# A change to a kernel

A Trainium2 kernel in raw Bass. Each change is traced through the code before it is run; then its result is given, and at the end why.

## The inputs

From the reference program:

~~~python
kernel_name = 'mk_lm_tower_d1_tok_ids512_r4_6a2ec4'
~~~

The reference program's inputs, by name, type and shape:

~~~text
x: int32 [8, 256]
L0_tok_W: float32 [128, 50257]
L0_tok_b: float32 [128]
L0_attn_Lambda_re: float32 [64]
L0_attn_Lambda_im: float32 [64]
L0_attn_B: float32 [64, 128, 2]
L0_attn_C: float32 [128, 64, 2]
L0_attn_D: float32 [128]
L0_attn_log_step: float32 [64, 1]
L0_ffn_router_w: float32 [8, 128]
L0_ffn_router_b: float32 [8]
L0_ffn_fc1_w: float32 [8, 512, 128]
L0_ffn_fc1_b: float32 [8, 512]
L0_ffn_fc2_w: float32 [8, 128, 256]
L0_ffn_fc2_b: float32 [8, 128]
~~~

## The kernel

This version passes the check below. Parts that the changes do not touch are left out, as marked.

~~~python
from contextlib import ExitStack
import numpy as np
import concourse.bass as bass
from concourse import mybir
F32 = mybir.dt.float32
BF16 = mybir.dt.bfloat16
I32 = mybir.dt.int32
U32 = mybir.dt.uint32
ALU = mybir.AluOpType
ACT = mybir.ActivationFunctionType
AX = mybir.AxisListType
P = 128
D = 128
SEQ = 256
NT = 16
GT = 4
NG = NT // GT
GW = GT * P
TOKENS = NT * P
NE = 8
# ... lines 21 to 27 stand in the diff
NTILES = TOKENS * K // P + NE - 1
SKIP = 1 << 20
EPS = 1e-5
MAGIC = 1.5 * 2.0 ** 23
# ... lines 32 to 39 left out
TWO_PI_3 = 2 * PI - TWO_PI_1 - TWO_PI_2
EXP_TAYLOR = [1 / 5040, 1 / 720, 1 / 120, 1 / 24, 1 / 6, 1 / 2, 1.0, 1.0]
# ... lines 42 to 51 stand in the diff
        def bank(name, shape=(P, 512), dt=F32):
            return ctx.enter_context(nc.psum_tensor(name, list(shape), dt))
        def sem(name):
            return ctx.enter_context(nc.semaphore(name))
        sorted_rows = nc.dram_tensor("sorted_rows", [SORTED, ROW], F32)
        results = nc.dram_tensor("results", [K * TOKENS, D], F32)
# ... lines 58 to 61 left out
        bm = sb("bm", [P, 2, D])
        cm = sb("cm", [P, 2, D])
        rw_sb = sb("rw_sb", [P, NE])
# ... lines 65 to 71 stand in the diff
        bias3 = sb("bias3", [3, NE * WE], BF16)
        ones3 = sb("ones3", [3, P], BF16)
# ... lines 74 to 83 stand in the diff
        pad = sb("pad", [P, ROW])
        col = sb("col", [P, 40])
# ... lines 86 to 114 left out
        rows = sb("rows", [P, K, NT, ROW])
        xnT = sb("xnT", [P, GW])
        top8 = sb("top8", [P, GT, 8])
        arg8 = sb("arg8", [P, GT, 8], U32)
        pick = sb("pick", [P, K, GT, NE], BF16)
        picks = sb("picks", [P, NE])
# ... lines 121 to 143 stand in the diff
        ysb = [sb(f"ysb{i}", [P, D]) for i in range(NTILES)]
        yres = sb("yres", [P, K, NT, D])
        ysum = sb("ysum", [P, GW])
        banks = [bank(f"bank{i}") for i in range(8)]
        ps_uT, ps_v, ps_vs = banks[0:3]
        ps_y = banks[3:5]
        ps_xT = banks[5:7]
# ... lines 151 to 163 stand in the diff
        s_frac = sem("s_frac"); s_trig = sem("s_trig"); s_radius = sem("s_radius"); s_decay = sem("s_decay")
        s_bbar = sem("s_bbar"); s_bbarTp = sem("s_bbarTp"); s_bbarT = sem("s_bbarT"); s_cmat = sem("s_cmat")
        s_split = sem("s_split"); s_biasp = sem("s_biasp"); s_bias = sem("s_bias")
        s_n1 = sem("s_n1"); s_un = sem("s_un"); s_uTp = sem("s_uTp"); s_uT = sem("s_uT")
# ... lines 168 to 177 stand in the diff
        s_gt = sem("s_gt"); s_gw = sem("s_gw")
        s_ys = sem("s_ys")
        s_yl = [sem(f"s_yl{g}") for g in range(NG)]; s_fin = sem("s_fin"); s_out = sem("s_out")
# ... lines 181 to 185 left out
        def _(sp):
            sp.dma_start(tok_sb[:, :], tok).then_inc(s_tok, 16)
            sp.dma_start(prm[:, :], prm_in).then_inc(s_prm, 16)
            sp.dma_start(bm[:, :, :], b_mat).then_inc(s_bc, 16)
            sp.dma_start(cm[:, :, :], c_mat).then_inc(s_bc, 16)
# ... lines 191 to 198 stand in the diff
            sp.wait_ge(s_gath[NG - 1], 16 * GT)
            for e in range(NE):
                sp.wait_ge(s_bu, e + 1)
                sp.dma_start(w_sb[:, e * WE:(e + 1) * WE], w_all[:, e * WE:(e + 1) * WE]).then_inc(s_w, 16)
                if e == 3:
                    sp.wait_ge(s_biasp, 1)
                    for k in range(3):
                        sp.dma_start(bias3[k:k + 1, :].rearrange("o (e c) -> o e c", e=NE)[:, :, 0:D],
                                     bias_p[:, k, :]).then_inc(s_bias, 16)
            def tile_row(i):
# ... lines 209 to 220 stand in the diff
            for g in range(0, NG, 2):
                sp.wait_ge(s_fin, g + 1)
                sp.dma_start(group_rows(out_rows, g * GW), res[:, GT * g:GT * g + GT, :]).then_inc(s_out, 16)
            sp.wait_ge(s_out, 16 * NG)
        @block.gpsimd
        def _(pool):
            gp = nc.gpsimd
            def gather(g):
                for j in range(GT):
                    t = GT * g + j
                    gp.indirect_dma_start(res[:, t, :], None, emb_table,
                                          bass.IndirectOffsetOnAxis(ap=tok_sb[:, t:t + 1], axis=0)
                                          ).then_inc(s_gath[g], 16)
            gp.iota(ktab[:, :], [[1, SEQ + 1]], base=0, channel_multiplier=0,
# ... lines 235 to 241 stand in the diff
            pool.wait_ge(s_tok, 16)
            gather(0)
            gather(1)
            gp.memset(ones_b[:, :], 1.0).then_inc(s_pool, 1)
            gp.iota(iota_e[:, :, :], [[0, GT], [1, NE]], base=0, channel_multiplier=0,
                    allow_small_or_imprecise_dtypes=True).then_inc(s_pool, 1)
            gp.iota(seen[:, 0, :], [[REGION // P, NE]], base=1, channel_multiplier=0,
                    allow_small_or_imprecise_dtypes=True).then_inc(s_pool, 1)
            gp.memset(one_row[:, :], 1.0).then_inc(s_pool, 1)
# ... lines 251 to 270 stand in the diff
            gp.memset(pad[:, D:D + 1].bitcast(I32), SKIP).then_inc(s_const, 1)
            gp.memset(ones3[:, :], 1.0).then_inc(s_ones3, 1)
            pool.wait_ge(s_const, 3)
            pool.wait_ge(s_b2, 16)
            gp.tensor_copy(bias_p[:, 0, :], bias_f[:, :]).then_inc(s_split, 1)
            pool.wait_ge(s_split, 1)
            gp.tensor_tensor(bias_r[:, :], bias_f[:, :], bias_p[:, 0, :], ALU.subtract).then_inc(s_split, 1)
            pool.wait_ge(s_split, 2)
            gp.tensor_copy(bias_p[:, 1, :], bias_r[:, :]).then_inc(s_split, 1)
            pool.wait_ge(s_split, 3)
# ... lines 281 to 287 stand in the diff
                for j in range(GT):
                    for k in range(K):
# ... lines 290 to 305 stand in the diff
            n = [0]
            def begin(ins):
                ins.then_inc(s_dve, 1)
                n[0] += 1
            def settle():
                dve.wait_ge(s_dve, n[0])
            def step(ins):
                begin(ins)
                settle()
# ... lines 315 to 442 left out
            def add_gelu(g):
                for h in range(2):
                    dve.wait_ge(s_gel, 2 * g + h + 1)
                    t = GT * g + 2 * h
                    e = res[:, t:t + 2, :].rearrange("p j d -> p (j d)")
                    step(v.tensor_tensor(e, e, gel[:, h * SEQ:(h + 1) * SEQ], ALU.add))
                    for j in range(2 * h, 2 * h + 2):
                        begin(v.bn_stats(stats[:, j, :], res[:, GT * g + j, :]))
                settle()
                if g >= 2:
                    dve.wait_ge(s_xn, GT * (g - 1))
                scalars(1, g, s_n2)
# ... lines 455 to 474 left out
            def find_slots(g):
                dve.wait_ge(s_pos, g + 1)
                step(v.tensor_tensor(ptmp[:, :, :, :],
                                     ps_pos[:, None, :].to_broadcast([P, K, GT * NE])
                                     .rearrange("p k (j e) -> p k j e", e=NE),
                                     pick[:, :, :, :], ALU.mult))
                with nc.allow_low_precision(reason="row numbers are exact integers"):
# ... lines 482 to 487 stand in the diff
            radius_and_inverse()
            input_matrix()
# ... lines 490 to 497 left out
            find_slots(0)
            add_gelu(1)
# ... lines 500 to 575 stand in the diff
                if g >= 1:
                    dve.wait_ge(s_fin, g)
# ... lines 578 to 582 left out
        def _(act):
# ... lines 584 to 591 left out
            def normed_u(g):
                act.wait_ge(s_n1, 2 * g + 2)
                for j in range(GT):
                    if g >= 1:
                        act.wait_ge(s_uTp, g)
                    a.activation(un[:, j, :], res[:, GT * g + j, :], ACT.Identity,
                                 bias=nmr[:, 0, g % 2, j:j + 1], scale=rstd[:, 0, g % 2, j:j + 1]
# ... lines 599 to 604 left out
            def gelu(g):
                for h in range(2):
# ... lines 607 to 609 left out
                    a.activation(gel[:, h * SEQ:(h + 1) * SEQ], ps_y[h][:, 0:SEQ], ACT.Gelu_apprx_tanh
                                 ).then_inc(s_gel, 1)
            def normed_x(g):
                act.wait_ge(s_n2, 2 * g + 2)
                for j in range(GT):
                    a.activation(rows[:, 0, GT * g + j, 0:D], res[:, GT * g + j, :], ACT.Identity,
# ... lines 616 to 621 stand in the diff
                        act.wait_ge(s_lg, g)
                    a.copy(xnT[:, h * SEQ:(h + 1) * SEQ], ps_xT[h][:, 0:SEQ]).then_inc(s_xnT, 1)
            def second_rows(g):
                act.wait_ge(s_xn, GT * g + GT)
                q = slice(GT * g, GT * g + GT)
                a.copy(rows[:, 1, q, 0:D], rows[:, 0, q, 0:D]).then_inc(s_rows, 1)
# ... lines 628 to 631 left out
            a.activation(decay[:, :].rearrange("p (b t) -> p b t", b=2),
                         ktab[:, None, 0:SEQ].to_broadcast([P, 2, SEQ]), ACT.Identity,
                         bias=col[:, 31:32], scale=0.0).then_inc(s_decay, 1)
# ... lines 635 to 639 left out
            normed_u(3); copy_uT(3)
            normed_x(1); copy_xnT(1); second_rows(1)
# ... lines 642 to 661 stand in the diff
                q = slice(CHUNKS[c], CHUNKS[c + 1])
                a.activation(gate_t[:, q], xt[:, q, D + 1], ACT.Tanh, scale=0.5).then_inc(s_gt, 1)
# ... lines 664 to 671 stand in the diff
                gate(i)
                if i in CHUNKS:
# ... lines 674 to 681 stand in the diff
                act.dma_start(yres[:, 1, GT * g:GT * g + GT, :], group_rows(results, TOKENS + g * GW)).then_inc(s_yl[g], 16)
            for g in range(1, NG, 2):
# ... lines 684 to 686 left out
        def _(pe):
            te = nc.tensor
            def turn_u(g):
                if g >= 1:
                    pe.wait_ge(s_uT, g)
                for j in range(GT):
                    pe.wait_ge(s_un, GT * g + j + 1)
                    ins = te.transpose(ps_uT[:, j * P:(j + 1) * P], un[:, j, :], ident[:, :])
# ... lines 695 to 703 left out
            def outputs(g, h):
                if g == 0:
                    pe.wait_ge(s_cmat, 3)
                else:
                    pe.wait_ge(s_gel, 2 * g)
                pe.wait_ge(s_zrot, 2 * g + 2)
                for j in range(2 * h, 2 * h + 2):
                    q = ps_y[h][:, (j % 2) * P:(j % 2 + 1) * P]
                    te.matmul(q, zrot[:, 0, j * P:(j + 1) * P], cmat[:, 0, :], start=True, stop=False)
# ... lines 713 to 718 stand in the diff
                        pe.wait_ge(s_xnT, 2 * g)
                    for j in range(2):
                        pe.wait_ge(s_xn, GT * g + 2 * h + j + 1)
                        ins = te.transpose(ps_xT[h][:, j * P:(j + 1) * P], rows[:, 0, GT * g + 2 * h + j, 0:D],
                                           ident[:, :])
                    ins.then_inc(s_xTp, 1)
            def logits(g):
                if g == 0:
                    pe.wait_ge(s_rw, 32)
                    pe.wait_ge(s_const, 1)
                else:
                    pe.wait_ge(s_slot, g)
                    pe.wait_ge(s_diff, 2 * g)
                te.matmul(ps_lg, one_row[:, :], rb_row[:, None, :].to_broadcast([1, GT, NE]), start=True, stop=False)
                for j in range(GT):
                    pe.wait_ge(s_xnT, 2 * g + j // 2 + 1)
                    ins = te.matmul(ps_lg[:, j * NE:(j + 1) * NE], xnT[:, j * P:(j + 1) * P], rw_sb[:, :],
                                    start=False, stop=(j == GT - 1))
                ins.then_inc(s_lg, 1)
            def positions(g):
                pe.wait_ge(s_pick, g + 1)
                if g >= 1:
                    pe.wait_ge(s_slot, g)
                    pe.wait_ge(s_seen, g)
                else:
                    pe.wait_ge(s_const, 1)
                te.matmul(ps_pos, ones_b[:, :],
                          seen[:, g:g + 1, :].to_broadcast([P, GT, NE]), start=True, stop=False)
                for k in range(K):
                    for j in range(GT - 1):
                        te.matmul(ps_pos[:, (j + 1) * NE:GT * NE], ones_b[:, :],
                                  pick[:, k, j:j + 1, :].to_broadcast([P, GT - 1 - j, NE]), start=False, stop=False)
                for k in range(K):
                    ins = te.matmul(ps_pos, before[:, :], pick[:, k, :, :].rearrange("p j e -> p (j e)"),
                                    start=False, stop=(k == K - 1))
                ins.then_inc(s_pos, 1)
# ... lines 755 to 771 left out
            turn_u(3)
            turn_x(1)
# ... lines 774 to 847 stand in the diff
    exponent = np.where(i % 2 == 0, i, i + 1).astype(np.float32) / np.float32(D)
    angle = (at / np.power(np.float32(10000.0), exponent)).astype(np.float32)
    table = np.where(i % 2 == 0, np.cos(angle), np.sin(angle)).astype(np.float32)
    return np.ascontiguousarray(table.reshape(P // 2, GT, D))
def constant_columns():
    top = np.repeat(np.array([1.0, 0.0], np.float32), P // 2)
    fixed = [np.float32(PI / 2)] + [np.float32(c) for c in EXP_TAYLOR[1:] + ROOT_SERIES * GT]
    return np.concatenate([top[:, None], 1 - top[:, None], np.tile(np.array(fixed, np.float32), (P, 1))], axis=1)
def kernel(**inputs):
# ... lines 857 to 859 left out
    lay = np.ascontiguousarray
    def twice(a):
# ... lines 862 to 867 stand in the diff
        "emb_b": lay(x["L0_tok_b"]),
        "pos": positions_table(),
        "prm_in": lay(np.concatenate([
            twice(x["L0_attn_Lambda_re"]), twice(x["L0_attn_Lambda_im"]), twice(x["L0_attn_log_step"]),
            x["L0_attn_D"].reshape(-1, 1), constant_columns()], axis=1)),
        "b_mat": lay(np.concatenate([b_in, b_in])),
# ... lines 874 to 884 stand in the diff
    args = [nc.dram_tensor(name, a.shape, mybir.dt.from_np(a.dtype), kind="ExternalInput").ap()
# ... lines 886 to 889 left out
~~~

## The check

Each version is built for the chip and then run in the instruction-level simulator with its race detector on. The run must end, and the outputs must be finite and agree with the reference within bounds. A version can fail by a data race, a semaphore race, a deadlock, NaN or inf, wrong values, a read of memory that it has not written, or a refusal by the build. The simulator fills memory that was never written with NaN and refuses most reads of bytes that still belong to an earlier tile.

## Change 1, to the kernel above

~~~diff
--- before.py
+++ after.py
@@ -21,7 +21,8 @@
 XE = NE + 1
 K = 2
 HID = 256
-WE = 2 * HID + 2 * D
+W1 = 2 * HID + 4
+WE = W1 + 2 * D
 ROW = D + 2
 REGION = TOKENS + P
 SORTED = NE * REGION
@@ -42,10 +43,21 @@
 NH = len(EXP_TAYLOR) - 1
 NPRM = 7 + NH + GT * NR
 AHEAD = 3
-CHUNKS = [0, 2, 4] + list(range(8, NTILES, 4)) + [NTILES]
+FULL = [g * GT * K - (NE - 1) for g in (2, 3)]
+SPAN = [(0, FULL[0]), (FULL[0], FULL[1]), (FULL[1], NTILES)]
+EARLY = FULL[1]
+LATE = NTILES - EARLY
+LONGEST = max(b - a for a, b in SPAN)
+CHUNKS = [0, 2, 4, FULL[0], 13, EARLY, 21, 25, 29, 33, 36, NTILES]
+MIXED = 8
 def chunk_of(i):
     return max(c for c in range(len(CHUNKS) - 1) if CHUNKS[c] <= i)
-def lm_tower(nc, tok, emb_table, emb_b, pos, prm_in, b_mat, c_mat, router_w, router_b, w_all, b1, b2, out):
+def sides(i):
+    return i % 2 if i >= MIXED else 0
+def bank_user(i):
+    earlier = [t for t in range(i) if sides(t) == sides(i)]
+    return earlier[-1] if earlier else None
+def lm_tower(nc, tok, emb_table, emb_b, pos, prm_in, b_mat, c_mat, router_w, router_b, w_all, b2, out):
     with ExitStack() as ctx:
         def sb(name, shape, dt=F32):
             return ctx.enter_context(nc.sbuf_tensor(name, shape, dt))
@@ -65,7 +77,6 @@
         rb_row = sb("rb_row", [1, NE])
         one_row = sb("one_row", [1, P])
         w_sb = sb("w_sb", [P, NE * WE])
-        b1_sb = sb("b1_sb", [XE, 2 * HID])
         bias_f = sb("bias_f", [NE, D])
         bias_r = sb("bias_r", [NE, D])
         bias_p = sb("bias_p", [NE, 3, D], BF16)
@@ -74,10 +85,11 @@
         ident = sb("ident", [P, P])
         ones_b = sb("ones_b", [P, P], BF16)
         before = sb("before", [P, P], BF16)
+        upto = sb("upto", [P, P], BF16)
         ktab = sb("ktab", [P, SEQ + 1])
         iota_e = sb("iota_e", [P, GT, NE])
         seen = sb("seen", [P, NG + 1, NE], BF16)
-        iota_t = sb("iota_t", [XE, NTILES])
+        iota_t = sb("iota_t", [XE, LONGEST])
         region_e = sb("region_e", [XE, 1])
         weight_e = sb("weight_e", [XE, 1])
         one_e = sb("one_e", [XE, 1])
@@ -121,23 +133,31 @@
         ptmp = sb("ptmp", [P, K, GT, NE])
         slot = sb("slot", [P, K, NT], I32)
         tab = sb("tab", [XE, 8])
+        ends = sb("ends", [XE, 2])
         tiles_b = sb("tiles_b", [XE, 1], BF16)
-        begun = sb("begun", [XE, NTILES])
-        owner = sb("owner", [XE, NTILES])
-        rowval = sb("rowval", [XE, NTILES])
-        rowcut = sb("rowcut", [XE, NTILES])
-        rowdup = sb("rowdup", [XE, NTILES])
+        tab_a = sb("tab_a", [NE, 8])
+        ends_a = sb("ends_a", [NE, 2])
+        tiles_a = sb("tiles_a", [NE, 1], BF16)
+        begun_a = sb("begun_a", [NE, LONGEST])
+        owner_a = sb("owner_a", [NE, LONGEST])
+        done = sb("done", [XE, 1])
+        begun = sb("begun", [XE, LATE])
+        owner = sb("owner", [XE, LATE])
+        rowval = sb("rowval", [XE, LATE])
+        rowcut = sb("rowcut", [XE, LATE])
+        rowdup = sb("rowdup", [XE, LATE])
+        row_t = sb("row_t", [1, LONGEST])
         ones_e = sb("ones_e", [XE, P])
         iota_p = sb("iota_p", [P, 1])
-        repeat = sb("repeat", [P, NTILES], I32)
-        dest = sb("dest", [P, NTILES], I32)
+        repeat = sb("repeat", [P, LATE], I32)
+        dest = sb("dest", [P, LATE], I32)
         tile_ri = sb("tile_ri", [1, NTILES], I32)
         tile_wi = sb("tile_wi", [1, NTILES], I32)
-        bias_t = sb("bias_t", [P, 4, NTILES])
+        warm = sb("warm", [1, 2])
         xt = sb("xt", [P, NTILES, ROW])
         gate_t = sb("gate_t", [P, NTILES])
         gate_w = sb("gate_w", [P, NTILES])
-        w1b = [sb(f"w1b{j}", [P, 2 * HID]) for j in range(3)]
+        w1b = [sb(f"w1b{j}", [P, W1]) for j in range(4)]
         xT = [sb(f"xT{j}", [P, P]) for j in range(2)]
         sil = [sb(f"sil{j}", [P, HID]) for j in range(2)]
         act_h = [sb(f"act_h{j}", [P, HID]) for j in range(2)]
@@ -151,13 +171,14 @@
         ps_lg = banks[7][:, 0:GT * NE]
         ps_pos = banks[7][:, GT * NE:2 * GT * NE]
         ps_bT = banks[7][:, 2 * GT * NE:2 * GT * NE + 2 * P]
-        ps_set = banks[0]
-        ps_t = banks[0:2]
-        ps_g = banks[2:4]
-        ps_l = banks[4:6]
-        ps_o = banks[6:8]
+        ps_tab = banks[0]
+        at_row, at_weight, at_dup = 8, 48, 128
+        ps_t = banks[6]
+        ps_g = banks[1:3]
+        ps_l = [banks[3], banks[5]]
+        ps_o = [banks[4], banks[7]]
         s_tok = sem("s_tok"); s_prm = sem("s_prm"); s_pos_in = sem("s_pos_in"); s_bc = sem("s_bc")
-        s_rw = sem("s_rw"); s_b2 = sem("s_b2"); s_w = sem("s_w"); s_biasz = sem("s_biasz")
+        s_rw = sem("s_rw"); s_b2 = sem("s_b2"); s_w = sem("s_w");
         s_ktab = sem("s_ktab"); s_rooth = sem("s_rooth"); s_ones3 = sem("s_ones3"); s_ident = sem("s_ident"); s_pool = sem("s_pool"); s_const = sem("s_const")
         s_dve = sem("s_dve"); s_act = sem("s_act")
         s_gath = [sem(f"s_gath{g}") for g in range(NG)]
@@ -168,10 +189,10 @@
         s_bu = sem("s_bu"); s_rotin = sem("s_rotin"); s_zrot = sem("s_zrot"); s_y = sem("s_y")
         s_gel = sem("s_gel"); s_n2 = sem("s_n2"); s_xn = sem("s_xn"); s_rows = sem("s_rows")
         s_xTp = sem("s_xTp"); s_xnT = sem("s_xnT"); s_lg = sem("s_lg"); s_pick = sem("s_pick")
-        s_seen = sem("s_seen"); s_pos = sem("s_pos"); s_diff = sem("s_diff"); s_slot = sem("s_slot"); s_scat = sem("s_scat")
+        s_seen = sem("s_seen"); s_pos = sem("s_pos"); s_diff = sem("s_diff"); s_slot = sem("s_slot"); s_scat = [sem(f"s_scat{g}") for g in range(NG)]
         s_cnt = sem("s_cnt"); s_tiles = sem("s_tiles"); s_begin = sem("s_begin"); s_owner = sem("s_owner")
-        s_tab = sem("s_tab"); s_table = sem("s_table"); s_pads = sem("s_pads")
-        s_repeat = sem("s_repeat"); s_dest = sem("s_dest"); s_biast = sem("s_biast"); s_biastc = sem("s_biastc")
+        s_tab = sem("s_tab"); s_table = sem("s_table"); s_done = sem("s_done"); s_pads = sem("s_pads")
+        s_dup = sem("s_dup"); s_repeat = sem("s_repeat"); s_dest = sem("s_dest"); s_rowt = sem("s_rowt")
         s_xt = [sem(f"s_xt{i}") for i in range(NTILES)]
         s_tp = sem("s_tp"); s_te = sem("s_te"); s_wb = sem("s_wb"); s_gate = sem("s_gate"); s_lin = sem("s_lin")
         s_sil = sem("s_sil"); s_a = sem("s_a"); s_op = sem("s_op"); s_oe = sem("s_oe")
@@ -191,8 +212,6 @@
             sp.dma_start(rw_sb[:, :], router_w).then_inc(s_rw, 16)
             sp.dma_start(rb_row[:, :], router_b).then_inc(s_rw, 16)
             sp.dma_start(bias_f[:, :], b2).then_inc(s_b2, 16)
-            sp.wait_ge(s_biasz, 1)
-            sp.dma_start(b1_sb[0:NE, :], b1).then_inc(s_w, 16)
             sp.wait_ge(s_const, 3)
             sp.dma_start(sorted_rows[:, :].rearrange("(e q) d -> q e d", e=NE)[0:P, :, :],
                          pad[:, None, :].to_broadcast([P, NE, ROW])).then_inc(s_pads, 16)
@@ -209,12 +228,17 @@
                 return sp.value_load(tile_ri[0:1, i:i + 1], min_val=0, max_val=SORTED - P)
             def load(i, r):
                 sp.dma_start(xt[:, i, :], sorted_rows[bass.ds(r, P), :]).then_inc(s_xt[i], 16)
-            sp.wait_ge(s_table, 2)
-            early = [tile_row(i) for i in range(AHEAD)]
-            sp.wait_ge(s_pads, 16)
-            sp.wait_ge(s_scat, 16 * K * NT)
-            for i in range(NTILES):
-                load(i, early[i] if i < AHEAD else tile_row(i))
+            landed = 0
+            for part, (lo, hi) in enumerate(SPAN):
+                sp.wait_ge(s_table, 2 * part + 2)
+                held = [tile_row(i) for i in range(lo, lo + AHEAD)]
+                if part == len(SPAN) - 1:
+                    sp.wait_ge(s_pads, 16)
+                for g in range(landed, part + 2):
+                    sp.wait_ge(s_scat[g], 16 * K * GT)
+                landed = part + 2
+                for i in range(lo, hi):
+                    load(i, held[i - lo] if i < lo + AHEAD else tile_row(i))
             sp.wait_ge(s_ys, 16 * NTILES)
             for g in range(NG):
                 sp.dma_start(yres[:, 0, GT * g:GT * g + GT, :], group_rows(results, g * GW)).then_inc(s_yl[g], 16)
@@ -235,7 +259,6 @@
                     allow_small_or_imprecise_dtypes=True).then_inc(s_ktab, 1)
             gp.memset(ident[:, :], 0.0).then_inc(s_pool, 1)
             gp.memset(root_h[:, :, :], 0.0).then_inc(s_rooth, 1)
-            gp.memset(b1_sb[:, :], 0.0).then_inc(s_biasz, 1)
             pool.wait_ge(s_pool, 1)
             gp.affine_select(out=ident[:, :], in_=ident[:, :], compare_op=ALU.not_equal, fill=1.0, base=0,
                              pattern=[[-1, P]], channel_multiplier=1).then_inc(s_ident, 1)
@@ -251,20 +274,24 @@
             pool.wait_ge(s_pool, 5)
             gp.affine_select(out=before[:, :], in_=ones_b[:, :], compare_op=ALU.is_gt, fill=0.0, base=0,
                              pattern=[[1, P]], channel_multiplier=-1).then_inc(s_pool, 1)
+            gp.affine_select(out=upto[:, :], in_=ones_b[:, :], compare_op=ALU.is_ge, fill=0.0, base=0,
+                             pattern=[[1, P]], channel_multiplier=-1).then_inc(s_pool, 1)
             gather(2)
             gather(3)
-            gp.iota(iota_t[:, :], [[1, NTILES]], base=0, channel_multiplier=0,
+            gp.iota(iota_t[:, :], [[1, LONGEST]], base=0, channel_multiplier=0,
                     allow_small_or_imprecise_dtypes=True).then_inc(s_pool, 1)
             gp.iota(region_e[:, :], [[0, 1]], base=P, channel_multiplier=REGION,
                     allow_small_or_imprecise_dtypes=True).then_inc(s_pool, 1)
             gp.iota(weight_e[:, :], [[0, 1]], base=0, channel_multiplier=WE,
                     allow_small_or_imprecise_dtypes=True).then_inc(s_pool, 1)
+            gp.iota(row_t[:, :], [[P, LONGEST]], base=0, channel_multiplier=0,
+                    allow_small_or_imprecise_dtypes=True).then_inc(s_rowt, 1)
             gp.memset(one_e[:, :], 1.0).then_inc(s_pool, 1)
             gp.memset(ones_e[:, :], 1.0).then_inc(s_pool, 1)
             gp.iota(iota_p[:, :], [[0, 1]], base=0, channel_multiplier=1,
                     allow_small_or_imprecise_dtypes=True).then_inc(s_pool, 1)
             gp.memset(pad[:, :], 0.0).then_inc(s_pool, 1)
-            pool.wait_ge(s_pool, 13)
+            pool.wait_ge(s_pool, 14)
             for k in range(K):
                 gp.iota(rows[:, k, :, D:D + 1].bitcast(I32).rearrange("p (g j) o -> p g (j o)", j=GT),
                         [[GW, NG], [1, GT]], base=k * TOKENS, channel_multiplier=GT).then_inc(s_const, 1)
@@ -281,7 +308,9 @@
             gp.tensor_tensor(bias_r[:, :], bias_r[:, :], bias_p[:, 1, :], ALU.subtract).then_inc(s_split, 1)
             pool.wait_ge(s_split, 4)
             gp.tensor_copy(bias_p[:, 2, :], bias_r[:, :]).then_inc(s_biasp, 1)
-            for g in range(NG):
+            bound = pool.alloc_register("last_result")
+            pool.reg_mov(bound, K * TOKENS - 1)
+            def scatter_rows(g):
                 pool.wait_ge(s_rows, g + 1)
                 pool.wait_ge(s_diff, 2 * g + 2)
                 pool.wait_ge(s_slot, g + 1)
@@ -290,16 +319,24 @@
                         t = GT * g + j
                         gp.indirect_dma_start(sorted_rows[:, :],
                                               bass.IndirectOffsetOnAxis(ap=slot[:, k, t:t + 1], axis=0),
-                                              rows[:, k, t, :], None).then_inc(s_scat, 16)
-            bound = pool.alloc_register("last_result")
-            pool.reg_mov(bound, K * TOKENS - 1)
-            for i in range(NTILES):
-                pool.wait_ge(s_dest, chunk_of(i) + 1)
+                                              rows[:, k, t, :], None).then_inc(s_scat[g], 16)
+            def scatter_result(i):
+                if i < EARLY:
+                    target = xt[:, i, D:D + 1].bitcast(I32)
+                else:
+                    pool.wait_ge(s_dest, chunk_of(i) - chunk_of(EARLY) + 1)
+                    target = dest[:, i - EARLY:i - EARLY + 1]
                 pool.wait_ge(s_oe, i + 1)
-                gp.indirect_dma_start(results[:, :],
-                                      bass.IndirectOffsetOnAxis(ap=dest[:, i:i + 1], axis=0),
+                gp.indirect_dma_start(results[:, :], bass.IndirectOffsetOnAxis(ap=target, axis=0),
                                       ysb[i][:, :], None, bounds_check=bound, oob_is_err=False
                                       ).then_inc(s_ys, 16)
+            for g in range(NG - 1):
+                scatter_rows(g)
+            scatter_result(0)
+            scatter_result(1)
+            scatter_rows(NG - 1)
+            for i in range(2, NTILES):
+                scatter_result(i)
         @block.vector
         def _(dve):
             v = nc.vector
@@ -482,6 +519,106 @@
                     v.tensor_reduce(slot[:, :, GT * g:GT * g + GT], ptmp[:, :, :, :], AX.X, ALU.add).then_inc(s_slot, 1)
                 dve.wait_ge(s_slot, g + 1)
                 dve.wait_ge(s_seen, g + 1)
+            start_a, end_a = ends_a[:, 0:1], ends_a[:, 1:2]
+            full_a, base_a, cut_a, take_a = (tab_a[:, i:i + 1] for i in range(4))
+            def early_counts(part):
+                if part == 0:
+                    begin(v.memset(done[:, :], 0.0))
+                    begin(v.tensor_scalar(weight_e[:, :], weight_e[:, :], float((NE - 1) * WE), None, ALU.min))
+                dve.wait_ge(s_cnt, part + 1)
+                step(v.tensor_scalar(full_a, ps_tab[0:NE, 0:1], region_e[0:NE, :], 1.0 / P, ALU.subtract, ALU.mult))
+                step(v.tensor_scalar(full_a, full_a, -(P - 1) / (2.0 * P), MAGIC, ALU.add, ALU.add))
+                v.scalar_tensor_tensor(tiles_a[:, :], full_a, MAGIC, done[0:NE, :],
+                                       ALU.subtract, ALU.add).then_inc(s_tiles, 1)
+                dve.wait_ge(s_tiles, part + 1)
+            def early_owners(part):
+                n_t = SPAN[part][1] - SPAN[part][0]
+                early_t = iota_t[0:NE, 0:n_t]
+                dve.wait_ge(s_begin, part + 1)
+                step(v.tensor_copy(ends_a[:, :], ps_tab[0:NE, 1:3]))
+                begin(v.tensor_scalar(begun_a[:, 0:n_t], early_t, start_a, None, ALU.is_ge))
+                begin(v.tensor_tensor(base_a, start_a, done[0:NE, :], ALU.add))
+                begin(v.tensor_scalar(cut_a, end_a, float(n_t), None, ALU.min))
+                begin(v.scalar_tensor_tensor(take_a, start_a, float(n_t), done[0:NE, :], ALU.min, ALU.add))
+                settle()
+                begin(v.scalar_tensor_tensor(owner_a[:, 0:n_t], early_t, end_a, begun_a[:, 0:n_t], ALU.is_lt, ALU.mult))
+                begin(v.scalar_tensor_tensor(base_a, base_a, -float(P), region_e[0:NE, :], ALU.mult, ALU.add))
+                settle()
+                v.tensor_tensor(done[0:NE, :], take_a, cut_a, ALU.subtract).then_inc(s_owner, 1)
+                dve.wait_ge(s_owner, part + 1)
+            def early_table(part):
+                lo, hi = SPAN[part]
+                dve.wait_ge(s_tab, part + 1)
+                v.tensor_tensor(tile_ri[:, lo:hi], ps_tab[0:1, at_row:at_row + hi - lo], row_t[:, 0:hi - lo],
+                                ALU.add).then_inc(s_table, 1)
+                v.tensor_copy(tile_wi[:, lo:hi], ps_tab[0:1, at_weight:at_weight + hi - lo]).then_inc(s_table, 1)
+            start, end = ends[:, 0:1], ends[:, 1:2]
+            last, count, tiles, rowbase, regdone = (tab[:, i:i + 1] for i in range(5))
+            late_t = iota_t[:, 0:LATE]
+            def late_counts():
+                begin(v.memset(last, float(P)))
+                begin(v.memset(count, float(NTILES * P)))
+                begin(v.scalar_tensor_tensor(regdone, done[:, :], -float(P), region_e[:, :], ALU.mult, ALU.add))
+                settle()
+                dve.wait_ge(s_cnt, 3)
+                step(v.tensor_copy(tab[0:NE, 0:1], ps_tab[0:NE, 0:1]))
+                step(v.tensor_tensor(tab[0:NE, 1:2], tab[0:NE, 0:1], region_e[0:NE, :], ALU.subtract))
+                begin(v.tensor_scalar(last, last, float(P), None, ALU.subtract))
+                step(v.tensor_scalar(tiles, count, P / 2 - 0.5, 1.0 / P, ALU.add, ALU.mult))
+                step(v.tensor_scalar(tiles, tiles, MAGIC, None, ALU.add))
+                v.scalar_tensor_tensor(tiles_b[:, :], tiles, MAGIC, done[:, :],
+                                       ALU.subtract, ALU.add).then_inc(s_tiles, 1)
+                dve.wait_ge(s_tiles, 3)
+            def late_owners():
+                dve.wait_ge(s_begin, 3)
+                step(v.tensor_copy(ends[:, :], ps_tab[0:XE, 1:3]))
+                begin(v.tensor_scalar(begun[:, :], late_t, start, None, ALU.is_ge))
+                begin(v.scalar_tensor_tensor(rowbase, start, -float(P), regdone, ALU.mult, ALU.add))
+                settle()
+                begin(v.scalar_tensor_tensor(owner[:, :], late_t, end, begun[:, :], ALU.is_lt, ALU.mult))
+                begin(v.tensor_scalar(rowval[:, :], late_t, float(P), rowbase, ALU.mult, ALU.add))
+                settle()
+                begin(v.scalar_tensor_tensor(rowcut[:, :], rowval[:, :], last, owner[:, :], ALU.min, ALU.mult))
+                v.scalar_tensor_tensor(rowdup[:, :], rowval[:, :], last, owner[:, :],
+                                       ALU.subtract, ALU.mult).then_inc(s_owner, 1)
+                settle()
+                dve.wait_ge(s_owner, 3)
+            def late_table():
+                dve.wait_ge(s_tab, 3)
+                v.tensor_copy(tile_ri[:, EARLY:NTILES], ps_tab[0:1, at_row:at_row + LATE]).then_inc(s_table, 1)
+                v.tensor_copy(tile_wi[:, EARLY:NTILES], ps_tab[0:1, at_weight:at_weight + LATE]).then_inc(s_table, 1)
+                dve.wait_ge(s_dup, 1)
+                v.tensor_scalar(repeat[:, :], ps_tab[:, at_dup:at_dup + LATE], iota_p[:, :], float(SKIP),
+                                ALU.is_gt, ALU.mult).then_inc(s_repeat, 1)
+            def expert_weights(i):
+                at = dve.value_load(tile_wi[0:1, i:i + 1], min_val=0, max_val=(NE - 1) * WE)
+                if i >= 4:
+                    dve.wait_ge(s_lin, i - 3)
+                    dve.wait_ge(s_sil, 2 * i - 6)
+                v.tensor_copy(w1b[i % 4][:, :], w_sb[:, bass.ds(at, W1)]).then_inc(s_wb, 1)
+            def gated(i):
+                for c in range(2):
+                    if c == 0:
+                        dve.wait_ge(s_wb, i + 1)
+                        dve.wait_ge(s_lin, i + 1)
+                        if i >= 2:
+                            dve.wait_ge(s_op, i - 1)
+                    dve.wait_ge(s_sil, 2 * i + c + 1)
+                    q = slice(c * P, (c + 1) * P)
+                    v.scalar_tensor_tensor(act_h[i % 2][:, q], ps_l[sides(i)][:, q],
+                                           w1b[i % 4][:, 2 * HID + 2 + c:2 * HID + 3 + c],
+                                           sil[i % 2][:, q], ALU.add, ALU.mult).then_inc(s_a, 1)
+            def weigh(i):
+                if i not in CHUNKS:
+                    return
+                c = CHUNKS.index(i)
+                dve.wait_ge(s_gt, c + 1)
+                q = slice(CHUNKS[c], CHUNKS[c + 1])
+                if q.start >= EARLY:
+                    r = slice(q.start - EARLY, q.stop - EARLY)
+                    dve.wait_ge(s_repeat, 1)
+                    v.tensor_tensor(dest[:, r], xt[:, q, D].bitcast(I32), repeat[:, r], ALU.add).then_inc(s_dest, 1)
+                v.tensor_scalar(gate_w[:, q], gate_t[:, q], 0.5, 0.5, ALU.mult, ALU.add).then_inc(s_gw, 1)
             positions_bias()
             dve.wait_ge(s_rooth, 1)
             embed(0)
@@ -500,76 +637,40 @@
             scan(2)
             choose(1)
             find_slots(1)
+            early_counts(0)
             add_gelu(2)
+            early_owners(0)
             scan(3)
+            early_table(0)
             choose(2)
-            find_slots(2)
-            add_gelu(3)
-            choose(3)
-            find_slots(3)
-            last, count, tiles, start, end, rowbase = (tab[:, i:i + 1] for i in range(6))
-            begin(v.memset(last, float(P)))
-            step(v.memset(count, float(NTILES * P)))
-            begin(v.tensor_scalar(weight_e[:, :], weight_e[:, :], float((NE - 1) * WE), None, ALU.min))
-            dve.wait_ge(s_cnt, 1)
-            step(v.tensor_copy(tab[0:NE, 0:1], ps_set[0:NE, 0:1]))
-            step(v.tensor_tensor(tab[0:NE, 1:2], tab[0:NE, 0:1], region_e[0:NE, :], ALU.subtract))
-            begin(v.tensor_scalar(last, last, float(P), None, ALU.subtract))
-            step(v.tensor_scalar(tiles, count, P / 2 - 0.5, 1.0 / P, ALU.add, ALU.mult))
-            step(v.tensor_scalar(tiles, tiles, MAGIC, None, ALU.add))
-            step(v.tensor_scalar(tiles, tiles, MAGIC, None, ALU.subtract))
-            v.tensor_copy(tiles_b[:, :], tiles).then_inc(s_tiles, 1)
-            dve.wait_ge(s_begin, 1)
-            step(v.tensor_copy(start, ps_set[0:XE, 1:2]))
-            begin(v.tensor_tensor(end, start, tiles, ALU.add))
-            step(v.tensor_scalar(begun[:, :], iota_t[:, :], start, None, ALU.is_ge))
-            begin(v.scalar_tensor_tensor(owner[:, :], iota_t[:, :], end, begun[:, :], ALU.is_lt, ALU.mult))
-            step(v.scalar_tensor_tensor(rowbase, start, -float(P), region_e[:, :], ALU.mult, ALU.add))
-            step(v.tensor_scalar(rowval[:, :], iota_t[:, :], float(P), rowbase, ALU.mult, ALU.add))
-            v.scalar_tensor_tensor(rowcut[:, :], rowval[:, :], last, owner[:, :],
-                                   ALU.min, ALU.mult).then_inc(s_owner, 1)
-            v.scalar_tensor_tensor(rowdup[:, :], rowval[:, :], last, owner[:, :],
-                                   ALU.subtract, ALU.mult).then_inc(s_owner, 1)
-            dve.wait_ge(s_tab, 1)
-            v.tensor_copy(tile_ri[:, :], ps_set[0:1, 8:8 + NTILES]).then_inc(s_table, 1)
-            v.tensor_copy(tile_wi[:, :], ps_set[0:1, 48:48 + NTILES]).then_inc(s_table, 1)
-            dve.wait_ge(s_biast, 1)
-            v.tensor_scalar(repeat[:, :], ps_set[:, 288:288 + NTILES], iota_p[:, :], float(SKIP),
-                            ALU.is_gt, ALU.mult).then_inc(s_repeat, 1)
-            v.tensor_copy(bias_t[:, :, :].rearrange("p c t -> p (c t)"),
-                          ps_set[:, 128:128 + 4 * NTILES]).then_inc(s_biastc, 1)
-            def expert_weights(i):
-                at = dve.value_load(tile_wi[0:1, i:i + 1], min_val=0, max_val=(NE - 1) * WE)
-                if i >= 3:
-                    dve.wait_ge(s_lin, i - 2)
-                v.tensor_copy(w1b[i % 3][:, :], w_sb[:, bass.ds(at, 2 * HID)]).then_inc(s_wb, 1)
-            def gated(i):
-                for c in range(2):
-                    if c == 0:
-                        dve.wait_ge(s_lin, i + 1)
-                        if i >= 2:
-                            dve.wait_ge(s_op, i - 1)
-                    dve.wait_ge(s_sil, 2 * i + c + 1)
-                    q = slice(c * P, (c + 1) * P)
-                    v.scalar_tensor_tensor(act_h[i % 2][:, q], ps_l[i % 2][:, q], bias_t[:, 2 + c, i:i + 1],
-                                           sil[i % 2][:, q], ALU.add, ALU.mult).then_inc(s_a, 1)
-            def weigh(c):
-                dve.wait_ge(s_gt, c + 1)
-                q = slice(CHUNKS[c], CHUNKS[c + 1])
-                v.tensor_tensor(dest[:, q], xt[:, q, D].bitcast(I32), repeat[:, q], ALU.add).then_inc(s_dest, 1)
-                v.tensor_scalar(gate_w[:, q], gate_t[:, q], 0.5, 0.5, ALU.mult, ALU.add).then_inc(s_gw, 1)
             dve.wait_ge(s_table, 2)
-            dve.wait_ge(s_w, 16 + 16 * NE)
+            dve.wait_ge(s_w, 16 * NE)
             expert_weights(0)
             expert_weights(1)
-            dve.wait_ge(s_repeat, 1)
-            dve.wait_ge(s_biastc, 1)
+            find_slots(2)
+            early_counts(1)
+            add_gelu(3)
             for i in range(NTILES):
                 if i + 2 < NTILES:
+                    if i + 2 == FULL[0]:
+                        dve.wait_ge(s_table, 4)
+                    if i + 2 == FULL[1]:
+                        dve.wait_ge(s_table, 6)
                     expert_weights(i + 2)
                 gated(i)
-                if i in CHUNKS:
-                    weigh(CHUNKS.index(i))
+                weigh(i)
+                if i == 0:
+                    early_owners(1)
+                if i == 1:
+                    choose(3)
+                if i == 2:
+                    find_slots(3)
+                    early_table(1)
+                    late_counts()
+                if i == 3:
+                    late_owners()
+                if i == 4:
+                    late_table()
             for g in range(NG):
                 dve.wait_ge(s_yl[g], 32)
                 q = slice(GT * g, GT * g + GT)
@@ -616,6 +717,11 @@
                                  bias=nmr[:, 1, g % 2, j:j + 1], scale=rstd[:, 1, g % 2, j:j + 1]
                                  ).then_inc(s_xn, 1)
             def copy_xnT(g):
+                if g == NG - 1:
+                    act.wait_ge(s_xTp, 2 * g + 2)
+                    act.wait_ge(s_lg, g)
+                    a.copy(xnT[:, :], ps_xT[0][:, :]).then_inc(s_xnT, 2)
+                    return
                 for h in range(2):
                     act.wait_ge(s_xTp, 2 * g + h + 1)
                     if g >= 1:
@@ -642,20 +748,22 @@
             gelu(2)
             normed_x(2); copy_xnT(2); second_rows(2)
             gelu(3)
-            normed_x(3); copy_xnT(3); second_rows(3)
+            act.wait_ge(s_rowt, 1)
+            a.activation(warm[:, :], row_t[:, 0:2], ACT.Silu)
             def turn_copy(i):
                 act.wait_ge(s_tp, i + 1)
                 if i >= 2:
                     act.wait_ge(s_lin, i - 1)
-                a.copy(xT[i % 2][:, :], ps_t[i % 2][:, 0:P]).then_inc(s_te, 1)
+                a.copy(xT[i % 2][:, :], ps_t[:, 0:P]).then_inc(s_te, 1)
             def gate(i):
                 act.wait_ge(s_gate, i + 1)
+                act.wait_ge(s_wb, i + 1)
                 if i >= 2:
                     act.wait_ge(s_a, 2 * i - 2)
                 for c in range(2):
                     q = slice(c * P, (c + 1) * P)
-                    a.activation(sil[i % 2][:, q], ps_g[i % 2][:, q], ACT.Silu, bias=bias_t[:, c, i:i + 1]
-                                 ).then_inc(s_sil, 1)
+                    a.activation(sil[i % 2][:, q], ps_g[i % 2][:, q], ACT.Silu,
+                                 bias=w1b[i % 4][:, 2 * HID + c:2 * HID + c + 1]).then_inc(s_sil, 1)
             def router_gates(c):
                 for i in range(CHUNKS[c], CHUNKS[c + 1]):
                     act.wait_ge(s_xt[i], 16)
@@ -664,8 +772,7 @@
             def keep(i):
                 act.wait_ge(s_op, i + 1)
                 act.wait_ge(s_gw, chunk_of(i) + 1)
-                a.activation(ysb[i][:, :], ps_o[i % 2][:, 0:D], ACT.Identity, scale=gate_w[:, i:i + 1]).then_inc(s_oe, 1)
-            act.wait_ge(s_biastc, 1)
+                a.activation(ysb[i][:, :], ps_o[sides(i)][:, 0:D], ACT.Identity, scale=gate_w[:, i:i + 1]).then_inc(s_oe, 1)
             turn_copy(0)
             turn_copy(1)
             for i in range(NTILES):
@@ -674,8 +781,13 @@
                     router_gates(CHUNKS.index(i))
                 if i + 2 < NTILES:
                     turn_copy(i + 2)
+                if i == 0:
+                    normed_x(3)
+                    copy_xnT(3)
                 if i >= 1:
                     keep(i - 1)
+                if i == 1:
+                    second_rows(3)
             keep(NTILES - 1)
             act.wait_ge(s_ys, 16 * NTILES)
             for g in range(NG):
@@ -713,6 +825,13 @@
                     te.matmul(q, zrot[:, 1, j * P:(j + 1) * P], cmat[:, 1, :], start=False, stop=False)
                     ins = te.matmul(q, uT[:, g % 2, j * P:(j + 1) * P], diag[:, :], start=False, stop=True)
                 ins.then_inc(s_y, 1)
+            def turn_last_x():
+                g = NG - 1
+                pe.wait_ge(s_xnT, 2 * g)
+                for j in range(GT):
+                    pe.wait_ge(s_xn, GT * g + j + 1)
+                    ins = te.transpose(ps_xT[0][:, j * P:(j + 1) * P], rows[:, 0, GT * g + j, 0:D], ident[:, :])
+                ins.then_inc(s_xTp, 2)
             def turn_x(g):
                 for h in range(2):
                     if g >= 1:
@@ -774,74 +893,114 @@
             logits(1)
             outputs(2, 0)
             positions(1)
+            def count_rows(part):
+                if part == 0:
+                    pe.wait_ge(s_uT, NG)
+                    pe.wait_ge(s_const, 1)
+                pe.wait_ge(s_seen, part + 2)
+                te.matmul(ps_tab[0:NE, 0:1], seen[:, part + 2, :], ones_b[:, 0:1], start=True, stop=True).then_inc(s_cnt, 1)
+            def find_ends(part):
+                n_e, n_tiles = (XE, tiles_b) if part == 2 else (NE, tiles_a)
+                pe.wait_ge(s_tiles, part + 1)
+                te.matmul(ps_tab[0:n_e, 1:2], before[0:n_e, 0:n_e], n_tiles[:, :], start=True, stop=True)
+                te.matmul(ps_tab[0:n_e, 2:3], upto[0:n_e, 0:n_e], n_tiles[:, :],
+                          start=True, stop=True).then_inc(s_begin, 1)
+            def list_tiles(part):
+                n_t = SPAN[part][1] - SPAN[part][0]
+                pe.wait_ge(s_owner, part + 1)
+                if part < 2:
+                    te.matmul(ps_tab[0:1, at_row:at_row + n_t], base_a, owner_a[:, 0:n_t], start=True, stop=True)
+                    te.matmul(ps_tab[0:1, at_weight:at_weight + n_t], weight_e[0:NE, :], owner_a[:, 0:n_t],
+                              start=True, stop=True).then_inc(s_tab, 1)
+                else:
+                    te.matmul(ps_tab[0:1, at_row:at_row + n_t], one_e[:, :], rowcut[:, :], start=True, stop=True)
+                    te.matmul(ps_tab[0:1, at_weight:at_weight + n_t], weight_e[:, :], owner[:, :],
+                              start=True, stop=True).then_inc(s_tab, 1)
+                    te.matmul(ps_tab[:, at_dup:at_dup + n_t], ones_e[:, :], rowdup[:, :],
+                              start=True, stop=True).then_inc(s_dup, 1)
+            base_a = tab_a[:, 1:2]
+            count_rows(0)
             outputs(2, 1)
             b_times_u(3)
+            find_ends(0)
             turn_x(2)
             logits(2)
+            list_tiles(0)
             outputs(3, 0)
             positions(2)
+            count_rows(1)
             outputs(3, 1)
-            turn_x(3)
-            logits(3)
-            positions(3)
-            pe.wait_ge(s_uT, NG)
-            pe.wait_ge(s_seen, NG)
-            te.matmul(ps_set[0:NE, 0:1], seen[:, NG, :], ones_b[:, 0:1], start=True, stop=True).then_inc(s_cnt, 1)
-            pe.wait_ge(s_tiles, 1)
-            te.matmul(ps_set[0:XE, 1:2], before[0:XE, 0:XE], tiles_b[:, :], start=True, stop=True).then_inc(s_begin, 1)
-            pe.wait_ge(s_owner, 2)
-            te.matmul(ps_set[0:1, 8:8 + NTILES], one_e[:, :], rowcut[:, :], start=True, stop=True)
-            te.matmul(ps_set[0:1, 48:48 + NTILES], weight_e[:, :], owner[:, :], start=True, stop=True).then_inc(s_tab, 1)
-            pe.wait_ge(s_w, 16 + 16 * NE)
-            pe.wait_ge(s_table, 2)
-            for c in range(4):
-                ins = te.matmul(ps_set[:, 128 + c * NTILES:128 + (c + 1) * NTILES], b1_sb[:, c * P:(c + 1) * P],
-                                owner[:, :], start=True, stop=True)
-            te.matmul(ps_set[:, 288:288 + NTILES], ones_e[:, :], rowdup[:, :], start=True, stop=True).then_inc(s_biast, 1)
-            pe.wait_ge(s_slot, NG)
-            pe.wait_ge(s_biastc, 1)
+            find_ends(1)
             def turn(i):
                 pe.wait_ge(s_xt[i], 16)
-                if i >= 2:
-                    pe.wait_ge(s_te, i - 1)
-                te.transpose(ps_t[i % 2][:, 0:P], xt[:, i, 0:D], ident[:, :]).then_inc(s_tp, 1)
+                if i == 0:
+                    pe.wait_ge(s_xnT, 2 * NG - 2)
+                else:
+                    pe.wait_ge(s_te, i)
+                te.transpose(ps_t[:, 0:P], xt[:, i, 0:D], ident[:, :]).then_inc(s_tp, 1)
             def first(i):
                 pe.wait_ge(s_wb, i + 1)
                 pe.wait_ge(s_te, i + 1)
                 if i >= 2:
                     pe.wait_ge(s_sil, 2 * i - 2)
+                if i == 0:
+                    pe.wait_ge(s_rotin, NG)
                 for c in range(2):
-                    ins = te.matmul(ps_g[i % 2][:, c * P:(c + 1) * P], w1b[i % 3][:, c * P:(c + 1) * P],
+                    ins = te.matmul(ps_g[i % 2][:, c * P:(c + 1) * P], w1b[i % 4][:, c * P:(c + 1) * P],
                                     xT[i % 2][:, :], start=True, stop=True)
                 ins.then_inc(s_gate, 1)
-                if i >= 2:
-                    pe.wait_ge(s_a, 2 * i - 2)
+                if bank_user(i) is None:
+                    pe.wait_ge(s_gel, 2 * NG - 1)
+                    pe.wait_ge(s_xnT, 2 * NG if i else 0)
+                else:
+                    pe.wait_ge(s_a, 2 * bank_user(i) + 2)
                 for c in range(2):
-                    ins = te.matmul(ps_l[i % 2][:, c * P:(c + 1) * P], w1b[i % 3][:, (2 + c) * P:(3 + c) * P],
+                    ins = te.matmul(ps_l[sides(i)][:, c * P:(c + 1) * P], w1b[i % 4][:, (2 + c) * P:(3 + c) * P],
                                     xT[i % 2][:, :], start=True, stop=True)
                 ins.then_inc(s_lin, 1)
             def second(i):
                 at = pe.value_load(tile_wi[0:1, i:i + 1], min_val=0, max_val=(NE - 1) * WE)
-                if i >= 2:
-                    pe.wait_ge(s_oe, i - 1)
+                if bank_user(i) is None:
+                    pe.wait_ge(s_gel, 2 * NG)
+                    pe.wait_ge(s_slot, NG if i else 0)
+                else:
+                    pe.wait_ge(s_oe, bank_user(i) + 1)
                 for c in range(2):
                     pe.wait_ge(s_a, 2 * i + c + 1)
-                    te.matmul(ps_o[i % 2][:, 0:D], act_h[i % 2][:, c * P:(c + 1) * P],
-                              w_sb[:, bass.ds(at + 2 * HID + c * D, D)], start=(c == 0), stop=False)
-                te.matmul(ps_o[i % 2][:, 0:D], ones3[:, :], bias3[:, bass.ds(at, D)],
+                    te.matmul(ps_o[sides(i)][:, 0:D], act_h[i % 2][:, c * P:(c + 1) * P],
+                              w_sb[:, bass.ds(at + W1 + c * D, D)], start=(c == 0), stop=False)
+                te.matmul(ps_o[sides(i)][:, 0:D], ones3[:, :], bias3[:, bass.ds(at, D)],
                           start=False, stop=True).then_inc(s_op, 1)
+            pe.wait_ge(s_table, 2)
+            pe.wait_ge(s_w, 16 * NE)
             pe.wait_ge(s_bias, 48)
             pe.wait_ge(s_ones3, 1)
-            pe.wait_ge(s_biastc, 1)
             turn(0)
             turn(1)
             first(0)
             for i in range(NTILES):
                 if i + 2 < NTILES:
                     turn(i + 2)
+                if i == 0:
+                    turn_last_x()
                 if i + 1 < NTILES:
                     first(i + 1)
+                if i == 0:
+                    list_tiles(1)
+                if i == FULL[0]:
+                    pe.wait_ge(s_table, 4)
+                if i == FULL[1]:
+                    pe.wait_ge(s_table, 6)
                 second(i)
+                if i == 0:
+                    logits(3)
+                if i == 1:
+                    positions(3)
+                    count_rows(2)
+                if i == 2:
+                    find_ends(2)
+                if i == 3:
+                    list_tiles(2)
 def positions_table():
     at = np.arange(1, SEQ + 1, dtype=np.float32)[:, None]
     i = np.arange(D)
@@ -862,6 +1021,9 @@
         return np.concatenate([a.reshape(-1, 1)] * 2)
     b_in = x["L0_attn_B"].transpose(0, 2, 1)
     c_in = x["L0_attn_C"].transpose(1, 2, 0)
+    fc1 = x["L0_ffn_fc1_w"].transpose(2, 0, 1)
+    fc1_bias = x["L0_ffn_fc1_b"].reshape(NE, 4, P).transpose(2, 0, 1)
+    fc2 = x["L0_ffn_fc2_w"].reshape(NE, D, 2, P).transpose(3, 0, 2, 1).reshape(P, NE, 2 * D)
     arrays = {
         "tok": lay(x["x"].reshape(NG, P, GT).transpose(1, 0, 2).reshape(P, NT)),
         "emb_table": lay(x["L0_tok_W"].T),
@@ -874,11 +1036,7 @@
         "c_mat": lay(np.concatenate([c_in, c_in[:, ::-1]])),
         "router_w": lay(x["L0_ffn_router_w"].T),
         "router_b": lay(x["L0_ffn_router_b"].reshape(1, NE)),
-        "w_all": lay(np.concatenate([
-            x["L0_ffn_fc1_w"].transpose(2, 0, 1),
-            x["L0_ffn_fc2_w"].reshape(NE, D, 2, P).transpose(3, 0, 2, 1).reshape(P, NE, 2 * D)], axis=2
-        ).reshape(P, NE * WE)),
-        "b1": lay(x["L0_ffn_fc1_b"]),
+        "w_all": lay(np.concatenate([fc1, fc1_bias, fc2], axis=2).reshape(P, NE * WE)),
         "b2": lay(x["L0_ffn_fc2_b"]),
     }
     nc = bacc.Bacc("TRN2", target_bir_lowering=False, num_devices=1)
~~~

### Trace

1. Hunks in order.
- Constants: W1=516, WE=772, FULL=[9,17], SPAN=(0,9),(9,17),(17,39), EARLY=17, LATE=22, LONGEST=22, CHUNKS; `sides` and `bank_user` are new.
- SBUF: `b1_sb` and `bias_t` go; `upto`, `tab_a`, `ends`, `done`, `row_t`, `warm` and a fourth `w1b` come.
- PSUM: `ps_tab`=bank 0, `ps_t`=6, `ps_g`=1,2, `ps_l`=3,5, `ps_o`=4,7.
- Semaphores: `s_scat` per group, `s_dup`, `s_rowt`; `s_biasz`, `s_biast`, `s_biastc` go.
- SP: loads in three parts. Pool: `upto`, `row_t`, interleaved scatters.
- DVE: tile tables in three parts, before and inside the expert loop. ACT and PE: group 3 moved into the loop.
- Host: fc1 bias packed into `w_all`.

2. Pool counts. `s_pool`: ident 1, ones_b 2, iota_e 3, seen 4, one_row 5, before 6, upto 7, iota_t 8, region_e 9, weight_e 10, one_e 11, ones_e 12, iota_p 13, pad 14. `pool.wait_ge(s_pool, 14)` agrees. DVE alters `weight_e` in `early_counts(0)`; `find_slots(0)` has waited `s_pos`, whose matmuls followed `s_const`≥1, which followed that 14.

3. Is `row_t` covered? It increments `s_rowt`, which only ACT waits on. DVE reads it in `early_table`. Pool issued later instructions whose `s_pool` counts DVE inherits; both `row_t` and the following `one_e` touch partition 0, so core 0, and each Q7 is strict FIFO. This is weak rather than broken.

4. Table arithmetic. `done` ends as minus the tiles taken: min(start,n)+done-min(end,n). Row = P*t + region - P*(start+done), which moves past taken tiles. Floor: x-127/256 rounded by MAGIC gives k for k and for k+127/128. Groups 0 and 1 give 16 tiles' worth of pairs, so at least 16-7=9 full tiles; groups 0 to 2 give 17. The late part uses ceil plus `done`, and the dummy row 8 gives row 0 (pads) with SKIP. Values hold.

5. Weights: 512+4+256=772 per expert, `at + W1 + c*D` reaches fc2, and bias columns 512..515 feed gate (0,1) and linear (2,3). `expert_weights(4)` waits `s_lin`≥1 and `s_sil`≥2, the readers of slot 0; `gated(0)` is earlier on DVE. Good.

6. Deadlock trips. PE at i=0: `turn(2)` needs `s_te`≥2, given before ACT's loop; `turn_last_x` needs `s_xn` to 16, from ACT after gate(0); `first(1)` needs `s_a`≥2; `list_tiles(1)` needs `s_owner`≥2 from `early_owners(1)` after gated(0); `logits(3)` needs `s_xnT`≥8. At i=1: `second(1)` needs `s_oe`≥1 from keep(0); `positions(3)` needs choose(3) at DVE i=1. At i=2: `find_slots(3)` needs `s_pos`=4, then `s_cnt`=3, then `find_ends(2)`. At i=3, `list_tiles(2)`; at i=4, `late_table`. Tile 9 needs `s_table`=4 and `s_scat[2]`; tile 17 needs 6 and `s_scat[3]`, issued after scatter_result(1). Tile 38 uses `s_dest`=7 with chunk 11 minus chunk 5 plus 1 = 7. No cycle.

7. Reused banks. Bank 6 first use waits `s_xnT`≥6. Bank 3 waits `s_gel`≥7, bank 4 `s_gel`≥8. Bank 5 is first used by tile 9 (`sides(9)`=1) after `s_xnT`≥8, bank 7 after `s_slot`≥4. Bank 0 starts with `pe.wait_ge(s_uT, NG)`. All closed.

8. Sorted rows: part 0 loads start after `s_scat[0]` and `[1]` while the pads and groups 2 and 3 still write. Bytes differ: full tiles only, regions start past the P pad rows. The unchanged kernel also has unordered scatters into `sorted_rows[:, :]`, so exact rows appear to matter there.

9. Bank 0 across its own users. The Trainium skill's PSUM page says two engines on one bank and quadrant collide even at disjoint columns, and guarding should be by bank. Part 0: `early_table(0)` precedes choose(2) on DVE, whose `s_seen` 3 gates `count_rows(1)`. That pair is ordered by DVE's queue.

10. Part 1: is `count_rows(2)` ordered against `early_table(1)`? PE runs `positions(3)` and then `pe.wait_ge(s_seen, part + 2)`, value 4. The printed `find_slots` has no `s_seen` increment but waits on it, so it comes from choose(3) or thereabouts, at DVE i=1 (its own line is left out). PE then writes `ps_tab[0:NE, 0:1]`. DVE at i=2 runs `find_slots(3)`, released by `s_pos`=4, then `v.tensor_tensor(tile_ri[:, lo:hi], ps_tab[0:1, at_row:...` after `s_tab`≥2, long met. Its `s_cnt` wait comes only in `late_counts`, after that read. Nothing orders matmul write and DVE read of bank 0, quadrant 0. Columns 0 and 8..15 are disjoint, but it is a bank conflict.

11. Part 2: in `list_tiles(2)` the weight matmul does `.then_inc(s_tab, 1)` and the `ps_tab[:, at_dup:...]` matmul follows with no wait. `late_table` waits `s_tab`≥3, reads columns 8..29 and 48..69, and waits `s_dup` only later. The old code had `pe.wait_ge(s_table, 2)` before its corresponding matmuls; that wait went. DVE's earlier waits in gated(4) reach only `s_op`≥3 and `s_lin`≥5, both before `second(3)`, so they do not cover the dup matmul. A second unordered pair in bank 0.

12. The unchanged `logits(g)` waits `s_slot`, which also guards other columns of bank 7, so that code keeps bank order. In likely timing DVE arrives well after both matmuls, so a checker that looks only at actual overlap or at bytes would stay quiet.

13. Weighing: arithmetic, counts and liveness hold. The fault met first is step 10, unordered bank 0 accesses by PE and DVE, followed by step 11. Both lack an ordering line, though an overlap in time is only possible. The forecast is a data race through a PSUM bank conflict, with real doubt over how strictly it is judged.

Verdict before the run: it fails with a data race (chance of passing: 42 in 100).

### Result

The version failed with a data race.

~~~text
PsumBankConflict: PSUM bank conflict (core 0): DVE READ(bank0) and the earlier PE WRITE(bank0) both use PSUM bank 0, partitions 0-31, and nothing orders them: the earlier instruction is PE instruction #179 and engine DVE is only synchronized with PE instructions through #178.
Prior Instruction I-3451 :  PE Matmult wait:S[s_seen]>=4 out=[dt.float32@bank0_set:[[512, 8], [1, 1]]] in=[dt.bfloat16@ones_b_set:[[128, 128], [1, 1]], dt.bfloat16@seen_set+32:[[40, 128], [1, 8]]] start_tensor_calc=True stop_tensor_calc=True tile_size=(128, 32) tile_position=(0, 0)  update:S[s_cnt]++1
Current Instruction I-1587 : DVE TensorTensor wait:S[s_tab]>=2 out=[dt.int32@tile_ri_set+9:[[39, 1], [1, 8]]] in=[dt.float32@bank0_set+8:[[512, 1], [1, 8]], dt.float32@row_t_set:[[22, 1], [1, 8]]] op=AluOpType.add  update:S[s_table]++1
~~~

## Trying a fix

Step 10 found it: PE #179 is `count_rows(2)` (`s_seen`>=4), and the DVE read is `early_table(1)` (`s_tab`>=2). PE needs that read's `s_table` count before writing. Step 11's twin needs `s_dup` before any `late_table` read, avoiding a PE stall on DVE.

~~~diff
--- before.py
+++ after.py
@@ -586,7 +586,7 @@
             def late_table():
                 dve.wait_ge(s_tab, 3)
+                dve.wait_ge(s_dup, 1)
                 v.tensor_copy(tile_ri[:, EARLY:NTILES], ps_tab[0:1, at_row:at_row + LATE]).then_inc(s_table, 1)
                 v.tensor_copy(tile_wi[:, EARLY:NTILES], ps_tab[0:1, at_weight:at_weight + LATE]).then_inc(s_table, 1)
-                dve.wait_ge(s_dup, 1)
                 v.tensor_scalar(repeat[:, :], ps_tab[:, at_dup:at_dup + LATE], iota_p[:, :], float(SKIP),
                                 ALU.is_gt, ALU.mult).then_inc(s_repeat, 1)
@@ -899,4 +899,5 @@
                     pe.wait_ge(s_const, 1)
                 pe.wait_ge(s_seen, part + 2)
+                pe.wait_ge(s_table, 2 * part)
                 te.matmul(ps_tab[0:NE, 0:1], seen[:, part + 2, :], ones_b[:, 0:1], start=True, stop=True).then_inc(s_cnt, 1)
             def find_ends(part):
~~~

`s_table`>=4 puts both reads of `early_table(1)` before `count_rows(2)`. DVE reaches them without it: `gated(2)` needs `first(2)` and `second(0)`, and `find_slots(3)` needs `positions(3)`, all earlier on PE. The dup matmul is the last write of bank 0, so `s_dup` closes `late_table`. No cycle appears. The remaining risk is a later fault that the first one hid, in bank reuse or in the DRAM rows. Chance of passing: 80 in 100.

The patched version failed with a data race.

~~~text
RaceCondition: Single-core race (core 0)
WRITE(w1b0) without proper synchronization with prior op READ(w1b0) which is DVE instruction #371, but this WRITE is only synchronized with DVE instructions through #369.
Prior Instruction I-1761 : DVE TensorScalarPtr wait:S[s_sil]>=17 out=[dt.float32@act_h0_set:[[256, 128], [1, 128]]] in=[dt.float32@bank3_set:[[512, 128], [1, 128]], dt.float32@w1b0_set+514:[[516, 128], [1, 1]], dt.float32@sil0_set:[[256, 128], [1, 128]]] op0=AluOpType.add reverse0=False op1=AluOpType.mult reverse1=False apply_transpose=False is_tensor_scalar_addr=False is_scalar_tensor_tensor=True is_tensor_tensor_scan=False negate_second_output=False  update:S[s_a]++1
Current Instruction I-1800 : DVE TensorCopy out=[dt.float32@w1b0_set:[[516, 128], [1, 516]]] in=[dt.float32@w_sb_set:R[DVE_tmp_1803][[6176, 128], [1, 516]]]  update:S[s_wb]++1
~~~

### A second try, on top of the first

The first try's fault is gone, and another that it hid now shows. The prior read of `w1b0`, DVE #371, is `gated(8)` with c=0: `s_sil`>=17 and column 514. The write is the copy in `expert_weights(12)`, covered only through #369. The change moved the linear bias into `w1b`, so DVE became a reader, but the reuse guard waits only for PE (`s_lin`) and ACT (`s_sil`). Earlier tiles were covered by luck: `first(i-3)` waited for `s_a` of tile i-4 on the same `ps_l` bank. From tile 9 the banks alternate: `first(9)` has no `bank_user` and waits for no `s_a`, and later tiles wait two back. A repair can wait for `s_a` of `gated(i-4)`, that is 2*i-6, before the copy. The guard serves every tile; no other printed loop buffer shows this slip.

~~~diff
--- before.py
+++ after.py
@@ -596,4 +596,5 @@
                     dve.wait_ge(s_lin, i - 3)
                     dve.wait_ge(s_sil, 2 * i - 6)
+                    dve.wait_ge(s_a, 2 * i - 6)
                 v.tensor_copy(w1b[i % 4][:, :], w_sb[:, bass.ds(at, W1)]).then_inc(s_wb, 1)
             def gated(i):
~~~

`gated(i-4)` raises `s_a` to 2*(i-4)+2 = 2*i-6, so both of its reads precede the copy. DVE issues it before `expert_weights(i)`: at i=4 it is `gated(0)`, at i=12 `gated(8)`, so the wait cannot close a cycle. No count or space changes. The run stopped in mid-loop, so the first use of bank 7 by tile 9 and the late tiles may still hide a fault, though their printed waits hold. Chance of passing: 82 in 100.

The patched version passed the check.

The patch cures both faults that the runs named; the `s_dup` move was not run alone. It was not run on a chip. The wait in `count_rows(2)` holds PE, and behind it `turn(4)` and `first(3)`, until `early_table(1)` has read, an overlap given up. For part 0 that line waits for 0, which does nothing. The two older waits in `expert_weights(i)` were redundant even without the new one: `gated(i-4)`, earlier on DVE, already waits for `s_lin`>=i-3 and `s_sil`>=2*i-6.

## Why change 1 failed

The PSUM page decides the first: two engines on one bank and quadrant must be ordered, whatever the columns. Before the change `pe.wait_ge(s_table, 2)` split reads from later matmuls. The second run shows that the checker does not take DVE queue order as finishing a read before a later write. Before the change DVE took its bias from `bias_t`, not from `w1b`. On a chip an actual overlap is error 1004 with wrong read data; whether these two accesses overlap there was not run. Nor was it run whether the `w1b` pair goes wrong on a chip.

The trace in hindsight. The forecast before the first run was right. Step 10 decided it and named the exact pair. Step 11 named a second unordered pair, the `at_dup` matmul against `late_table`'s first copies; the failing run stopped before reaching it, and the patched version closes it with the moved `s_dup` wait.

Step 5 is where the hidden fault slipped through: it tested slot 0 for `expert_weights(4)` alone and passed the DVE reader with "`gated(0)` is earlier on DVE". The second run refuses that ground at the first reuse that no semaphore happened to cover.

Step 6 miscounts tile 38: `chunk_of(38)` is 10, since index 11 of `CHUNKS` is only the end mark, so its wait is for `s_dest`≥10 - 5 + 1 = 6. That equals the six increments that `weigh` makes from tile 17 on (a wait for 7 would never be met), so the step's finding of no cycle stands.

Step 10's source of the fourth `s_seen` rested on left-out lines. Step 12's doubt about disjoint columns and actual overlap is settled: the checker wants an order.

To carry over. When work of two engines is interleaved over one shared PSUM bank, check each access by one engine against every access by the other to the same bank and quadrant, earlier or later in the code. Semaphores, together with queue order, must put one before the other, whatever the columns. When a change gives a reused buffer a new reader, check that some wait before the rewrite covers that read, even if the writer is the same engine, and add the reader's semaphore to the reuse guard where none does.
